# A change to a kernel

A Trainium2 kernel in raw Bass. Each change is traced through the code before it is run; then its result is given, and at the end why.

## The inputs

From the reference program:

~~~python
kernel_name = 'mk_cond_resid_d4_seqx_r4_f90f0a'
~~~

The reference program's inputs, by name, type and shape:

~~~text
x: float32 [4, 512, 256]
cond_8: float32 [4, 8]
L0_cond_weight: float32 [8, 256, 256]
L0_cond_mask: float32 [256, 256]
L0_cond_bias: float32 [256]
L1_cond_W_base: float32 [256, 256]
L1_cond_b_base: float32 [256]
L1_cond_As: float32 [8, 16, 256]
L1_cond_Bs: float32 [8, 256, 16]
L2_cond_W_up: float32 [8, 512, 256]
L2_cond_b_up: float32 [8, 512]
L2_cond_W_gate: float32 [8, 512, 256]
L2_cond_b_gate: float32 [8, 512]
L2_cond_W_down: float32 [8, 256, 512]
L2_cond_b_down: float32 [8, 256]
L3_cond_skill_gate: float32 [8, 256, 1024]
L3_cond_skill_up: float32 [8, 256, 1024]
L3_cond_skill_down: float32 [8, 1024, 256]
L3_cond_shared_gate: float32 [256, 1024]
L3_cond_shared_up: float32 [256, 1024]
L3_cond_shared_down: float32 [1024, 256]
~~~

## The kernel

This version passes the check below. Parts that the changes do not touch are left out, as marked.

~~~python
from contextlib import ExitStack
import concourse.bass as bass
from concourse import mybir
ALU = mybir.AluOpType
ACT = mybir.ActivationFunctionType
AX = mybir.AxisListType
F32 = mybir.dt.float32
F32R = mybir.dt.float32r
U32 = mybir.dt.uint32
P = 128
B, T, D = 4, 512, 256
KD = D // P
G = 8
H2 = 512
H3 = 1024
TOP_K = 2
W_SCALE = 1.0 / 12
LORA_SCALE = 32.0 / 16
RANK = 16
LIN0 = KD * P
DOWN0 = 2 * KD * P
UNIT = DOWN0 + D
CHUNK = 2
U2 = H2 // P
U3 = H3 // P
C2, C3 = U2 // CHUNK, U3 // CHUNK
RAW = 5
RING = 5
# ... lines 29 to 45 stand in the diff
C_BIAS0 = C_MASK + KD * D
C_BIAS1 = C_BIAS0 + KD
CONSTS = C_BIAS1 + KD
TAB = G + 1
BIAS2 = 2 * U2 + KD
def build(nc, tab, x, w0, consts, w2, bias2, w3, out):
    with ExitStack() as ctx:
        def sb(name, shape, dt=F32):
            return ctx.enter_context(nc.sbuf_tensor(name, shape, dt))
        def bank(name):
            return ctx.enter_context(nc.psum_tensor(name, [P, T], F32))
        def sem(name):
            return ctx.enter_context(nc.semaphore(name))
        tab_sb = sb("tab_sb", [P, B, TAB])
        cur = sb("cur", [P, TAB])
        ranked = sb("ranked", [P, B, G])
        expert_ids = sb("expert_ids", [P, B * G], U32)
        neg_max = sb("neg_max", [P, B])
        exps = sb("exps", [P, B, G])
        exp_sum = sb("exp_sum", [P, B])
        inv_sum = sb("inv_sum", [P, B])
        top_p = sb("top_p", [P, TOP_K, B])
        top_sum = sb("top_sum", [P, B])
        inv_top = sb("inv_top", [P, B])
        top_w = sb("top_w", [P, TOP_K, B])
        top_ws = sb("top_ws", [P, TOP_K, B])
        mix = sb("mix", [P, B, TOP_K])
        cur_mix = sb("cur_mix", [P, TOP_K])
        const_sb = sb("const_sb", [P, CONSTS])
        w0_raw = sb("w0_raw", [P, G, KD * D])
        w0_sum = sb("w0_sum", [P, KD * D])
        w0_h, w0_l = sb("w0_h", [P, KD, D], F32R), sb("w0_l", [P, KD, D], F32R)
        a_h, a_l = sb("a_h", [P, D], F32R), sb("a_l", [P, D], F32R)
        b_f = sb("b_f", [P, D])
        b_h, b_l = sb("b_h", [P, D], F32R), sb("b_l", [P, D], F32R)
        w1_f = sb("w1_f", [P, KD * D])
# ... lines 82 to 88 stand in the diff
        raw = sb("raw", [P, RAW, CHUNK * UNIT])
        ring_h, ring_l = sb("ring_h", [P, RING, UNIT], F32R), sb("ring_l", [P, RING, UNIT], F32R)
        shared_h, shared_l = sb("shared_h", [P, U3, UNIT], F32R), sb("shared_l", [P, U3, UNIT], F32R)
        act_out = sb("act_out", [P, 2, T])
        hid_f = sb("hid_f", [P, 2, T])
        hid_h, hid_l = sb("hid_h", [P, HID, T], F32R), sb("hid_l", [P, HID, T], F32R)
        act_ps = [bank(f"act_ps{i}") for i in range(2)]
        lin_ps = [bank(f"lin_ps{i}") for i in range(2)]
        aux_ps = [bank(f"aux_ps{i}") for i in range(KD)]
        out_ps = [bank(f"out_ps{i}") for i in range(KD)]
        tab_loaded, const_loaded = sem("tab_loaded"), sem("const_loaded")
        w0_loaded = [sem(f"w0_loaded{i}") for i in range(G // 2)]
        x_moved = sem("x_moved")
# ... lines 102 to 134 stand in the diff
            for k in range(KD):
                last = product(pe, act_ps[par][:, :], w_h[:, k * P:(k + 1) * P], w_l[:, k * P:(k + 1) * P],
                               m_h[:, k, :], m_l[:, k, :], k == 0, k == KD - 1)
            last.then_inc(act_ready, 1)
            if may_wait:
                pe.wait_ge(hid_done, n - 1)
            for k in range(KD):
                c = LIN0 + k * P
# ... lines 143 to 176 stand in the diff
            return ring_h[:, ring_pos(q), :], ring_l[:, ring_pos(q), :]
        def split_places(first, b, j, u, kind, i, q):
            buf, times = chunk_raw(first, b, j)
            h, l = unit_weights(kind, i, q)
            return raw[:, buf, u * UNIT:(u + 1) * UNIT], h, l, raw_loaded[buf], times
        def split_high(act, no, places, freed):
            src, h, _, loaded, times = places
            act.wait_ge(loaded, 16 * times)
            if freed is not None:
                act.wait_ge(down_done, freed)
            nc.scalar.activation(h, src, ACT.Copy).then_inc(weight_high, 1)
        def split_low(dve, no, places):
# ... lines 189 to 194 stand in the diff
                freed = unit_no(b, 0)
            else:
                freed = unit_no(b, streamed[q - RING]) + 1
            return split_no(b, q), split_places(LEAD, b, q // CHUNK, q % CHUNK, "ring", 0, q), freed
        def unit_activation(act, n, par, kind, i, may_wait):
            act.wait_ge(act_ready, n + 1)
            if may_wait:
                act.wait_ge(hid_done, n - 1)
            if kind == "layer2":
                nc.scalar.activation(act_out[:, par, :], act_ps[par][:, :], ACT.Silu,
                                     bias=bias2_sb[:, i:i + 1]).then_inc(act_done, 1)
            else:
# ... lines 207 to 220 stand in the diff
            dve.wait_ge(lin_ready, n + 1)
            if kind == "shared":
                ins = nc.vector.tensor_tensor(hid_f[:, par, :], act_out[:, par, :], lin_ps[par][:, :], ALU.mult)
            elif kind == "expert":
                e = i // U3
                ins = nc.vector.scalar_tensor_tensor(
                    out=hid_f[:, par, :], in0=act_out[:, par, :], scalar=cur_mix[:, e:e + 1],
                    in1=lin_ps[par][:, :], op0=ALU.mult, op1=ALU.mult)
            else:
                ins = nc.vector.scalar_tensor_tensor(
                    out=hid_f[:, par, :], in0=lin_ps[par][:, :], scalar=bias2_sb[:, U2 + i:U2 + i + 1],
                    in1=act_out[:, par, :], op0=ALU.add, op1=ALU.mult)
            ins.then_inc(hid_done, 1)
            dve.wait_ge(hid_done, n + 1)
            if may_wait:
                dve.wait_ge(down_done, n - (HID - 1))
            nc.vector.tensor_copy(hid_h[:, buf, :], hid_f[:, par, :]).then_inc(hid_high, 1)
            dve.wait_ge(hid_high, n + 1)
# ... lines 239 to 273 stand in the diff
                if s > 0:
                    dve.wait_ge(w0_step, W0_STEPS * b + s)
                if s == 0:
                    ins = nc.vector.tensor_scalar(w0_sum[:, :], w0_raw[:, 0, :], cur[:, 0:1], None, ALU.mult)
                elif s < G:
                    ins = nc.vector.scalar_tensor_tensor(
                        out=w0_sum[:, :], in0=w0_raw[:, s, :], scalar=cur[:, s:s + 1], in1=w0_sum[:, :],
                        op0=ALU.mult, op1=ALU.add)
                elif s == G:
                    ins = nc.vector.tensor_tensor(w0_sum[:, :], w0_sum[:, :],
                                                  const_sb[:, C_MASK:C_MASK + KD * D], ALU.mult)
                elif s == G + 1:
                    ins = nc.vector.tensor_copy(w0_h.rearrange("p k o -> p (k o)"), w0_sum[:, :])
                else:
# ... lines 288 to 319 stand in the diff
                if wait:
                    sp.wait_ge(weight_split, b * STREAMED + CHUNK * (first + j - RAW + 1))
                sp.dma_start(raw[:, buf, :], src).then_inc(raw_loaded[buf], 16)
# ... lines 323 to 329 stand in the diff
            load_layer2(0, 0, 0, 0)
# ... lines 331 to 336 stand in the diff
                    e3 = sp.value_load(expert_ids[0:1, bass.ds(b * G + e, 1)], min_val=0, max_val=G - 1)
# ... lines 338 to 371 stand in the diff
                            layer1_products(pe, b + 1)
# ... lines 373 to 400 stand in the diff
        GATE_NEG = 2 * B + 1
        @block.scalar
        def _(act):
            act.dma_start(x_f[:, :, :], x[:, 0, :, :]).then_inc(x_moved, 16)
            act.wait_ge(gate_step, GATE_NEG)
            for b in range(B):
                ins = nc.scalar.activation(exps[:, b, :], ranked[:, b, :], ACT.Exp, bias=neg_max[:, b:b + 1],
# ... lines 408 to 432 stand in the diff
                act.dma_start(x_f[:, :, :], x[:, bass.ds(b, 1), :, :]).then_inc(x_moved, 16)
            def store(b):
                for m in range(KD):
# ... lines 436 to 464 stand in the diff
        @block.vector
        def _(dve):
            step = 0
            def gate(ins):
# ... lines 469 to 474 stand in the diff
            dve.wait_ge(gate_step, step)
            for b in range(B):
                gate(nc.vector.max_index(expert_ids[:, b * G:(b + 1) * G], ranked[:, b, :], tab_sb[:, b, 0:G]))
            dve.wait_ge(gate_step, step)
# ... lines 479 to 552 stand in the diff
                            after_layer1(dve, b + 1)
                        if s == AT_L2_END:
                            after_layer2(dve, b + 1, unit_no(b, AT_L2_END - LAG))
                    if kind == "layer2" and i == 0:
                        dve.wait_ge(bias2_loaded, 16 * (b + 2))
# ... lines 558 to 584 stand in the diff
           L3_cond_shared_down):
    import numpy as np
    import concourse.bacc as bacc
    from concourse.bass_utils import run_bass_kernel_spmd
    def features_first(a):
        a = np.asarray(a)
        a = a.reshape(*a.shape[:-2], a.shape[-2] // P, P, a.shape[-1])
        return np.moveaxis(a, -2, -3)
    def columns(v):
        return features_first(np.asarray(v)[..., None])[..., 0]
    def units(into_act, linear, down):
        e, _, hidden = into_act.shape
        n = hidden // P
        def up(a):
            a = a.reshape(e, KD, P, n, P).transpose(0, 3, 2, 1, 4)
            return a.reshape(e, n, P, KD * P)
        packed = np.concatenate([up(into_act), up(linear), down.reshape(e, n, P, D)], axis=-1)
        packed = packed.reshape(e, n // CHUNK, CHUNK, P, UNIT).transpose(0, 1, 3, 2, 4)
        return packed.reshape(e * n // CHUNK, P, CHUNK * UNIT)
    def swap(a):
        return np.swapaxes(np.asarray(a), -1, -2)
    cond = np.asarray(cond_8)
    tab = np.concatenate([np.broadcast_to(cond[None], (P, B, G)),
                          np.repeat(cond.T, RANK, axis=0)[:, :, None]], axis=-1)
    consts = np.concatenate([
        np.asarray(L1_cond_As).reshape(G * RANK, D),
        np.asarray(L1_cond_Bs).transpose(0, 2, 1).reshape(G * RANK, D),
        features_first(swap(L1_cond_W_base)).reshape(P, KD * D),
        features_first(swap(L0_cond_mask)).reshape(P, KD * D),
        columns(L0_cond_bias), columns(L1_cond_b_base)], axis=1)
    arrays = {
        "tab": tab,
        "x": features_first(swap(x)).transpose(1, 0, 2, 3),
        "w0": features_first(swap(L0_cond_weight)).transpose(1, 0, 2, 3).reshape(P, G, KD * D),
        "consts": consts,
        "w2": units(swap(L2_cond_W_up), swap(L2_cond_W_gate), swap(L2_cond_W_down)),
        "bias2": np.concatenate([columns(L2_cond_b_up), columns(L2_cond_b_gate), columns(L2_cond_b_down)], axis=-1),
# ... lines 622 to 627 left out
    ins = [nc.dram_tensor(k, v.shape, mybir.dt.from_np(v.dtype), kind="ExternalInput").ap()
           for k, v in arrays.items()]
    out = nc.dram_tensor("out_dram", (P, B, KD, T), F32, kind="ExternalOutput").ap()
# ... lines 631 to 633 left out
    return np.ascontiguousarray(np.asarray(got).transpose(1, 3, 2, 0).reshape(B, T, D))
~~~

## The check

Each version is built for the chip and then run in the instruction-level simulator with its race detector on. The run must end, and the outputs must be finite and agree with the reference within bounds. A version can fail by a data race, a semaphore race, a deadlock, NaN or inf, wrong values, a read of memory that it has not written, or a refusal by the build. The simulator fills memory that was never written with NaN and refuses most reads of bytes that still belong to an earlier tile. The race detector takes semaphore waits and drains, with what follows from them, as order. Queue order serves between TensorE's matmuls and transposes, except in the row-tile case below; on another engine it does not order a compute instruction's write after an earlier compute instruction's read, whatever the distance. It also counts as data races, when nothing orders them, two engines on one PSUM bank and 32-partition quadrant, reads included; two matmuls from different row tiles of one tiling mode into one bank and quadrant; and two Pool instructions in which different Q7 cores both read or both write the same 16 partitions, the cores being counted from each operand's start partition. A wait on an engine's compute instruction covers its earlier compute instructions. Most reads of SBUF or PSUM bytes last written under another tensor's name are refused, padding included.

## Change 1, to the kernel above

~~~diff
--- before.py
+++ after.py
@@ -29,17 +29,21 @@
 LAG = 2
 HID = 4
 STREAM = (
-    [("shared", i) for i in range(U3)] + [("expert", i) for i in range(U3)]
-    + [("layer2", i) for i in range(U2)] + [("expert", U3 + i) for i in range(U3)]
+    [("shared", i) for i in range(U3)] + [("expert", i) for i in range(U3 + U3 // 2)]
+    + [("layer2", i) for i in range(U2)] + [("expert", i) for i in range(U3 + U3 // 2, 2 * U3)]
 )
 LAST_STREAM = [s for s in STREAM if s[0] != "layer2"]
 SLOTS = len(STREAM)
 STREAMED = U3 + U2 + U3
 CHUNKS = STREAMED // CHUNK
 assert STREAMED % RING == 0 and CHUNKS % RAW == 0 and SLOTS % HID == 0
-AT_EFF, AT_L0, AT_L1 = 3, 6, 10
-AT_X0 = 2
-AT_L2_END = U3 + U3 + U2 + LAG
+OWN_X = 4
+AT_COPY_X = 0
+AT_LOAD_X = 2
+AT_X0 = 4
+AT_B, AT_EFF, AT_L0, AT_L1 = 1, 4, 8, 12
+W0_AT = {0: range(0, 3), 1: range(3, 5), 2: range(5, 7), 3: range(7, 9), 4: range(9, G + 3)}
+AT_L2_END = STREAM.index(("layer2", U2 - 1)) + LAG + 1
 C_A, C_B = 0, D
 C_W = C_B + D
 C_MASK = C_W + KD * D
@@ -82,7 +86,7 @@
         w1_h, w1_l = sb("w1_h", [P, KD, D], F32R), sb("w1_l", [P, KD, D], F32R)
         bias2_sb = sb("bias2_sb", [P, BIAS2])
         x_f = sb("x_f", [P, KD, T])
-        xf_h, xf_l = sb("xf_h", [P, KD, T], F32R), sb("xf_l", [P, KD, T], F32R)
+        xf_h, xf_l = sb("xf_h", [P, 2, KD, T], F32R), sb("xf_l", [P, 2, KD, T], F32R)
         x_3 = sb("x_3", [P, KD, T])
         x3_h, x3_l = sb("x3_h", [P, KD, T], F32R), sb("x3_l", [P, KD, T], F32R)
         out_sb = sb("out_sb", [P, KD, T])
@@ -102,33 +106,54 @@
         bias2_loaded = sem("bias2_loaded")
         raw_loaded = [sem(f"raw_loaded{i}") for i in range(RAW)]
         gate_step, exp_done, mix_copied = sem("gate_step"), sem("exp_done"), sem("mix_copied")
-        a_split = sem("a_split")
-        cur_copied, b_step = sem("cur_copied"), sem("b_step")
-        w0_step, w1_step = sem("w0_step"), sem("w1_step")
-        eff_done, l0_done, l1_done = sem("eff_done"), sem("l0_done"), sem("l1_done")
+        a_high, a_split = sem("a_high"), sem("a_split")
+        cur_copied, b_scaled, b_high, b_split = sem("cur_copied"), sem("b_scaled"), sem("b_high"), sem("b_split")
+        w0_step = sem("w0_step")
+        w1_added, w1_high, w1_split = sem("w1_added"), sem("w1_high"), sem("w1_split")
+        eff_done, l0_done, l1_done, l2_half = sem("eff_done"), sem("l0_done"), sem("l1_done"), sem("l2_half")
         x_updated, x_high, x_split = sem("x_updated"), sem("x_high"), sem("x_split")
         x3_high, x3_split, x3_copied = sem("x3_high"), sem("x3_split"), sem("x3_copied")
         weight_high, weight_split = sem("weight_high"), sem("weight_split")
         act_ready, lin_ready = sem("act_ready"), sem("lin_ready")
         act_done, hid_done = sem("act_done"), sem("hid_done")
         hid_high, hid_split, down_done = sem("hid_high"), sem("hid_split"), sem("down_done")
-        out_ready = sem("out_ready")
+        out_half, out_ready = sem("out_half"), sem("out_ready")
         def unit_no(b, slot):
             return b * SLOTS + (U2 + slot)
         def split_no(b, q):
             return b * STREAMED + (U2 + U3 + q)
-        RING_UNITS = [s for s, (kind, _) in enumerate(STREAM) if kind != "shared"]
-        LAST_RING_UNITS = [s for s, (kind, _) in enumerate(LAST_STREAM) if kind != "shared"]
+        def update_no(b, step, k):
+            return b * (3 * KD) + ((step - 1) * KD + k)
+        def x_no(b, step, k):
+            return b * (4 * KD) + (step * KD + k)
         def ring_pos(q):
             return (U2 + q) % RING
         def chunk_raw(first, b, j):
             return (first + j) % RAW, b * (CHUNKS // RAW) + ((first + j) // RAW + 1)
         LEAD = C2 + C3
-        AUX_W = aux_ps[0]
         def product(pe, ps, w_h, w_l, m_h, m_l, first, last):
             nc.tensor.matmul(ps, w_h, m_h, start=first, stop=False)
             nc.tensor.matmul(ps, w_l, m_h, start=False, stop=False)
             return nc.tensor.matmul(ps, w_h, m_l, start=False, stop=last)
+        def products_by_chunk(pe, targets, x_h, x_l, x_first):
+            for k in range(KD):
+                pe.wait_ge(x_high, x_first + (k + 1))
+                for ps, w_h, w_l in targets:
+                    nc.tensor.matmul(ps, w_h(k), x_h[:, k, :], start=k == 0, stop=False)
+                    nc.tensor.matmul(ps, w_l(k), x_h[:, k, :], start=False, stop=False)
+                pe.wait_ge(x_split, x_first + (k + 1))
+                lasts = [nc.tensor.matmul(ps, w_h(k), x_l[:, k, :], start=False, stop=k == KD - 1)
+                         for ps, w_h, w_l in targets]
+            return lasts
+        def first_up_products(pe, n, par, w_h, w_l, x_h, x_l, x_first, may_wait):
+            if may_wait:
+                pe.wait_ge(act_done, n - 1)
+                pe.wait_ge(hid_done, n - 1)
+            act_last, lin_last = products_by_chunk(pe, [
+                (ps[par][:, :], lambda k, c=c: w_h[:, c + k * P:c + k * P + P], lambda k, c=c: w_l[:, c + k * P:c + k * P + P])
+                for ps, c in ((act_ps, 0), (lin_ps, LIN0))], x_h, x_l, x_first)
+            act_last.then_inc(act_ready, 1)
+            lin_last.then_inc(lin_ready, 1)
         def up_products(pe, n, par, w_h, w_l, m_h, m_l, may_wait):
             if may_wait:
                 pe.wait_ge(act_done, n - 1)
@@ -143,34 +168,39 @@
                 last = product(pe, lin_ps[par][:, :], w_h[:, c:c + P], w_l[:, c:c + P],
                                m_h[:, k, :], m_l[:, k, :], k == 0, k == KD - 1)
             last.then_inc(lin_ready, 1)
-        def down_products(pe, n, buf, w_h, w_l, banks, first, final):
+        def down_products(pe, n, buf, w_h, w_l, banks, first, final, half):
             pe.wait_ge(hid_split, n + 1)
             for m in range(KD):
                 c = DOWN0 + m * P
                 last = product(pe, banks[m][:, :], w_h[:, c:c + P], w_l[:, c:c + P],
                                hid_h[:, buf, :], hid_l[:, buf, :], first, final)
+                if final and m == 0:
+                    last.then_inc(half, 1)
             last.then_inc(down_done, 1)
-        def effective_products(pe, b):
-            pe.wait_ge(b_step, 3 * b + 3)
+        def effective_products(pe, b, ps):
+            pe.wait_ge(b_split, b + 1)
             for m in range(KD):
-                last = product(pe, AUX_W[:, m * D:(m + 1) * D], a_h[:, m * P:(m + 1) * P], a_l[:, m * P:(m + 1) * P],
+                last = product(pe, ps[:, m * D:(m + 1) * D], a_h[:, m * P:(m + 1) * P], a_l[:, m * P:(m + 1) * P],
                                b_h[:, :], b_l[:, :], True, True)
             last.then_inc(eff_done, 1)
-        def dense_products(pe, w_h, w_l, done):
+        def layer0_products(pe, b):
+            pe.wait_ge(w0_step, W0_STEPS * b + W0_STEPS)
+            pe.wait_ge(x_split, x_no(b, 0, KD))
+            pe.wait_ge(w1_added, b + 1)
             for m in range(KD):
                 for k in range(KD):
-                    last = product(pe, aux_ps[m][:, :], w_h[:, k, m * P:(m + 1) * P], w_l[:, k, m * P:(m + 1) * P],
-                                   xf_h[:, k, :], xf_l[:, k, :], k == 0, k == KD - 1)
-            last.then_inc(done, 1)
-        def layer0_products(pe, b):
-            pe.wait_ge(w0_step, W0_STEPS * b + W0_STEPS)
-            pe.wait_ge(x_split, 3 * b + 1)
-            pe.wait_ge(w1_step, 3 * b + 1)
-            dense_products(pe, w0_h, w0_l, l0_done)
+                    last = product(pe, aux_ps[m][:, :], w0_h[:, k, m * P:(m + 1) * P], w0_l[:, k, m * P:(m + 1) * P],
+                                   xf_h[:, 0, k, :], xf_l[:, 0, k, :], k == 0, k == KD - 1)
+                last.then_inc(l0_done, 1)
         def layer1_products(pe, b):
-            pe.wait_ge(w1_step, 3 * b + 3)
-            pe.wait_ge(x_split, 3 * b + 2)
-            dense_products(pe, w1_h, w1_l, l1_done)
+            pe.wait_ge(w1_split, b + 1)
+            pe.wait_ge(x_updated, update_no(b, 1, KD))
+            lasts = products_by_chunk(pe, [
+                (aux_ps[m][:, :], lambda k, m=m: w1_h[:, k, m * P:(m + 1) * P],
+                 lambda k, m=m: w1_l[:, k, m * P:(m + 1) * P]) for m in range(KD)],
+                xf_h[:, 1], xf_l[:, 1], x_no(b, 1, 0))
+            for last in lasts:
+                last.then_inc(l1_done, 1)
         def unit_weights(kind, i, q):
             if kind == "shared":
                 return shared_h[:, i, :], shared_l[:, i, :]
@@ -189,6 +219,10 @@
             src, h, l, _, _ = places
             dve.wait_ge(weight_high, no + 1)
             nc.vector.tensor_tensor(l, src, h.bitcast(F32), ALU.subtract).then_inc(weight_split, 1)
+        def lead_places(no):
+            if no < U2:
+                return split_places(0, 0, no // CHUNK, no % CHUNK, "layer2", no, no - U2)
+            return split_places(0, 0, no // CHUNK, no % CHUNK, "shared", no - U2, 0)
         def ring_job(b, q, streamed):
             slot = streamed[q]
             if q < RING:
@@ -207,14 +241,24 @@
                 nc.scalar.activation(act_out[:, par, :], act_ps[par][:, :],
                                      ACT.Gelu_apprx_tanh).then_inc(act_done, 1)
         def front_high(act, b, step, lead=False):
-            if step == 0:
-                act.wait_ge(x_moved, 16 * (1 + KD) * b + 16 - (0 if lead else 16 * KD))
-            else:
-                act.wait_ge(x_updated, 3 * b + step)
-            nc.scalar.activation(xf_h[:, :, :], x_f[:, :, :], ACT.Copy).then_inc(x_high, 1)
-        def enter_layer3(act, b):
-            act.wait_ge(x_updated, 3 * b + 3)
-            act.wait_ge(lin_ready, unit_no(b, 0))
+            for k in range(KD):
+                if step:
+                    act.wait_ge(x_updated, update_no(b, step, k) + 1)
+                elif lead:
+                    act.wait_ge(x_moved, 16)
+                elif k == 0:
+                    act.wait_ge(x_moved, 16 * (1 + KD) * b + 16 - 16 * KD)
+                nc.scalar.activation(xf_h[:, step % 2, k, :], x_f[:, k, :], ACT.Copy).then_inc(x_high, 1)
+        def scale_b(act, b):
+            act.wait_ge(cur_copied, b + 1)
+            nc.scalar.activation(b_f[:, :], const_sb[:, C_B:C_B + D], ACT.Copy, scale=cur[:, G:G + 1])\
+                .then_inc(b_scaled, 1)
+            act.wait_ge(b_scaled, b + 1)
+            nc.scalar.activation(b_h[:, :], b_f[:, :], ACT.Copy).then_inc(b_high, 1)
+        def high_w1(act, b):
+            act.wait_ge(w1_added, b + 1)
+            nc.scalar.activation(w1_h.rearrange("p k o -> p (k o)"), w1_f[:, :], ACT.Copy).then_inc(w1_high, 1)
+        def high_x3(act, b):
             nc.scalar.activation(x3_h[:, :, :], x_f[:, :, :], ACT.Copy).then_inc(x3_high, 1)
         def unit_hidden(dve, n, par, buf, kind, i, may_wait):
             dve.wait_ge(act_done, n + 1)
@@ -239,35 +283,33 @@
             nc.vector.tensor_tensor(hid_l[:, buf, :], hid_f[:, par, :], hid_h[:, buf, :].bitcast(F32),
                                     ALU.subtract).then_inc(hid_split, 1)
         def front_low(dve, b, step):
-            dve.wait_ge(x_high, 3 * b + step + 1)
-            nc.vector.tensor_tensor(xf_l[:, :, :], x_f[:, :, :], xf_h[:, :, :].bitcast(F32),
-                                    ALU.subtract).then_inc(x_split, 1)
-        def add_to_x(bias):
+            for k in range(KD):
+                dve.wait_ge(x_high, x_no(b, step, k) + 1)
+                nc.vector.tensor_tensor(xf_l[:, step % 2, k, :], x_f[:, k, :], xf_h[:, step % 2, k, :].bitcast(F32),
+                                        ALU.subtract).then_inc(x_split, 1)
+        def add_to_x(m, bias):
+            nc.vector.scalar_tensor_tensor(
+                out=x_f[:, m, :], in0=aux_ps[m][:, :], scalar=bias[:, m:m + 1], in1=x_f[:, m, :],
+                op0=ALU.add, op1=ALU.add).then_inc(x_updated, 1)
+        def after_layer0(dve, b):
             for m in range(KD):
-                last = nc.vector.scalar_tensor_tensor(
-                    out=x_f[:, m, :], in0=aux_ps[m][:, :], scalar=bias[:, m:m + 1], in1=x_f[:, m, :],
-                    op0=ALU.add, op1=ALU.add)
-            last.then_inc(x_updated, 1)
-        def after_layer0(dve, b):
-            dve.wait_ge(l0_done, b + 1)
-            add_to_x(const_sb[:, C_BIAS0:C_BIAS0 + KD])
+                dve.wait_ge(l0_done, KD * b + m + 1)
+                add_to_x(m, const_sb[:, C_BIAS0:C_BIAS0 + KD])
         def after_layer1(dve, b):
-            dve.wait_ge(l1_done, b + 1)
-            add_to_x(const_sb[:, C_BIAS1:C_BIAS1 + KD])
+            for m in range(KD):
+                dve.wait_ge(l1_done, KD * b + m + 1)
+                add_to_x(m, const_sb[:, C_BIAS1:C_BIAS1 + KD])
         def after_layer2(dve, b, used):
+            dve.wait_ge(l2_half, b + 1)
+            add_to_x(0, bias2_sb[:, 2 * U2:2 * U2 + KD])
             dve.wait_ge(down_done, used)
-            add_to_x(bias2_sb[:, 2 * U2:2 * U2 + KD])
+            add_to_x(1, bias2_sb[:, 2 * U2:2 * U2 + KD])
         def take_columns(dve, b):
             src = tab_sb[:, b, :] if isinstance(b, int) else tab_sb[:, bass.ds(b, 1), :]
             nc.vector.tensor_copy(cur[:, :], src).then_inc(cur_copied, 1)
-        def scale_b(dve, b):
-            dve.wait_ge(cur_copied, b + 1)
-            nc.vector.tensor_scalar(b_f[:, :], const_sb[:, C_B:C_B + D], cur[:, G:G + 1], LORA_SCALE,
-                                    ALU.mult, ALU.mult).then_inc(b_step, 1)
-            dve.wait_ge(b_step, 3 * b + 1)
-            nc.vector.tensor_copy(b_h[:, :], b_f[:, :]).then_inc(b_step, 1)
-            dve.wait_ge(b_step, 3 * b + 2)
-            nc.vector.tensor_tensor(b_l[:, :], b_f[:, :], b_h[:, :].bitcast(F32), ALU.subtract).then_inc(b_step, 1)
+        def low_b(dve, b):
+            dve.wait_ge(b_high, b + 1)
+            nc.vector.tensor_tensor(b_l[:, :], b_f[:, :], b_h[:, :].bitcast(F32), ALU.subtract).then_inc(b_split, 1)
         W0_STEPS = G + 3
         def w0_steps(dve, b, steps):
             for s in steps:
@@ -288,32 +330,38 @@
                     ins = nc.vector.tensor_tensor(w0_l.rearrange("p k o -> p (k o)"), w0_sum[:, :],
                                                   w0_h.rearrange("p k o -> p (k o)").bitcast(F32), ALU.subtract)
                 ins.then_inc(w0_step, 1)
-        def finish_w1(dve, b):
+        def add_w1(dve, b, ps):
             dve.wait_ge(eff_done, b + 1)
-            nc.vector.tensor_tensor(w1_f[:, :], AUX_W[:, :], const_sb[:, C_W:C_W + KD * D], ALU.add)\
-                .then_inc(w1_step, 1)
-            dve.wait_ge(w1_step, 3 * b + 1)
-            nc.vector.tensor_copy(w1_h.rearrange("p k o -> p (k o)"), w1_f[:, :]).then_inc(w1_step, 1)
-            dve.wait_ge(w1_step, 3 * b + 2)
+            nc.vector.scalar_tensor_tensor(
+                out=w1_f[:, :], in0=ps[:, :], scalar=LORA_SCALE, in1=const_sb[:, C_W:C_W + KD * D],
+                op0=ALU.mult, op1=ALU.add).then_inc(w1_added, 1)
+        def low_w1(dve, b):
+            dve.wait_ge(w1_high, b + 1)
             nc.vector.tensor_tensor(w1_l.rearrange("p k o -> p (k o)"), w1_f[:, :],
                                     w1_h.rearrange("p k o -> p (k o)").bitcast(F32), ALU.subtract)\
-                .then_inc(w1_step, 1)
-        def split_layer3_input(dve, b):
+                .then_inc(w1_split, 1)
+        def low_x3(dve, b):
             dve.wait_ge(x3_high, b + 1)
             nc.vector.tensor_tensor(x3_l[:, :, :], x_f[:, :, :], x3_h[:, :, :].bitcast(F32),
                                     ALU.subtract).then_inc(x3_split, 1)
-        def finish_batch(dve, used):
-            dve.wait_ge(down_done, used)
+        def copy_x3(dve):
+            nc.vector.tensor_copy(x_3[:, :, :], x_f[:, :, :]).then_inc(x3_copied, 1)
+        def finish_batch(dve, b, used):
             for m in range(KD):
+                if m == 0:
+                    dve.wait_ge(out_half, b + 1)
+                else:
+                    dve.wait_ge(down_done, used)
                 nc.vector.tensor_tensor(out_sb[:, m, :], out_ps[m][:, :], x_3[:, m, :], ALU.add)\
                     .then_inc(out_ready, 1)
         block = ctx.enter_context(nc.Block())
         @block.sync
         def _(sp):
             sp.dma_start(tab_sb[:, :, :], tab).then_inc(tab_loaded, 16)
-            sp.dma_start(const_sb[:, :], consts).then_inc(const_loaded, 16)
             for i in range(G // 2):
                 sp.dma_start(w0_raw[:, 2 * i:2 * i + 2, :], w0[:, 2 * i:2 * i + 2, :]).then_inc(w0_loaded[i], 16)
+                if i == 1:
+                    sp.dma_start(const_sb[:, :], consts).then_inc(const_loaded, 16)
             sp.wait_ge(gate_step, 2 * B)
             def load_chunk(first, b, j, src, wait):
                 buf, _ = chunk_raw(first, b, j)
@@ -323,7 +371,7 @@
             def load_layer2(first, b, j0, of):
                 e2 = sp.value_load(expert_ids[0:1, bass.ds(of * G, 1)], min_val=0, max_val=G - 1)
                 if first:
-                    sp.wait_ge(x_updated, 3 * of)
+                    sp.wait_ge(x_updated, update_no(of, 1, 0))
                 sp.dma_start(bias2_sb[:, :], bias2[bass.ds(e2, 1), :, :]).then_inc(bias2_loaded, 16)
                 for c in range(C2):
                     load_chunk(first, b, j0 + c, w2[bass.ds(e2 * C2 + c, 1), :, :], first > 0)
@@ -331,6 +379,7 @@
             for c in range(C3):
                 j = C2 + c
                 load_chunk(0, 0, j, w3[G * C3 + c, :, :], j >= RAW)
+            L2_AFTER = (1, C3 // 2 - 1)
             def load_pass(b, last):
                 j = 0
                 for e in range(TOP_K):
@@ -338,34 +387,36 @@
                     for c in range(C3):
                         load_chunk(LEAD, b, j, w3[bass.ds(e3 * C3 + c, 1), :, :], True)
                         j += 1
-                    if e == 0 and not last:
-                        load_layer2(LEAD, b, j, b + 1)
-                        j += C2
+                        if (e, c) == L2_AFTER and not last:
+                            load_layer2(LEAD, b, j, b + 1)
+                            j += C2
             with sp.Fori(0, B - 1) as b:
                 load_pass(b, False)
             load_pass(B - 1, True)
         @block.tensor
         def _(pe):
-            pe.wait_ge(a_split, 2)
-            effective_products(pe, 0)
+            pe.wait_ge(a_split, 1)
+            effective_products(pe, 0, out_ps[0])
             layer0_products(pe, 0)
             layer1_products(pe, 0)
-            pe.wait_ge(x_split, 3)
             for n in range(U2 + LAG):
                 if n < U2:
                     pe.wait_ge(weight_split, n + 1)
                     w = unit_weights("layer2", n, n - U2)
-                    up_products(pe, n, n % 2, *w, xf_h, xf_l, n >= 2)
+                    if n == 0:
+                        first_up_products(pe, n, n % 2, *w, xf_h[:, 0], xf_l[:, 0], x_no(0, 2, 0), False)
+                    else:
+                        up_products(pe, n, n % 2, *w, xf_h[:, 0], xf_l[:, 0], n >= 2)
                 if n >= LAG:
                     d = n - LAG
                     w = unit_weights("layer2", d, d - U2)
-                    down_products(pe, d, d % HID, *w, aux_ps, d == 0, d == U2 - 1)
+                    down_products(pe, d, d % HID, *w, aux_ps, d == 0, d == U2 - 1, l2_half)
             def one_pass(b, stream):
                 streamed = [s for s, (kind, _) in enumerate(stream) if kind != "shared"]
                 for s in range(len(stream) + LAG):
                     if stream is STREAM:
                         if s == AT_EFF:
-                            effective_products(pe, b + 1)
+                            effective_products(pe, b + 1, aux_ps[0])
                         if s == AT_L0:
                             layer0_products(pe, b + 1)
                         if s == AT_L1:
@@ -373,28 +424,36 @@
                     if s < len(stream):
                         kind, i = stream[s]
                         q = streamed.index(s) if kind != "shared" else 0
+                        w = unit_weights(kind, i, q)
+                        if s == OWN_X:
+                            pe.wait_ge(x3_split, b + 1)
+                        if kind == "layer2" and i == 0:
+                            pe.wait_ge(x_split, x_no(b + 1, 2, KD))
+                        if kind == "shared":
+                            pe.wait_ge(weight_split, U2 + i + 1)
+                        else:
+                            pe.wait_ge(weight_split, split_no(b, q) + 1)
                         if s == 0:
-                            pe.wait_ge(x3_split, b + 1)
-                            pe.wait_ge(weight_split, split_no(0, 0))
-                        if kind == "layer2" and i == 0:
-                            pe.wait_ge(x_split, 3 * (b + 1) + 3)
-                        if kind != "shared":
-                            pe.wait_ge(weight_split, split_no(b, q) + 1)
-                        front = kind == "layer2"
-                        up_products(pe, unit_no(b, s), s % 2, *unit_weights(kind, i, q),
-                                    xf_h if front else x3_h, xf_l if front else x3_l, True)
+                            first_up_products(pe, unit_no(b, s), s % 2, *w, xf_h[:, 1], xf_l[:, 1],
+                                              x_no(b, 3, 0), True)
+                        elif kind == "layer2":
+                            up_products(pe, unit_no(b, s), s % 2, *w, xf_h[:, 0], xf_l[:, 0], True)
+                        elif s < OWN_X:
+                            up_products(pe, unit_no(b, s), s % 2, *w, xf_h[:, 1], xf_l[:, 1], True)
+                        else:
+                            up_products(pe, unit_no(b, s), s % 2, *w, x3_h, x3_l, True)
                     if s >= LAG:
                         d = s - LAG
                         kind, i = stream[d]
                         q = streamed.index(d) if kind != "shared" else 0
+                        w = unit_weights(kind, i, q)
                         if d == 0:
                             pe.wait_ge(x3_copied, b + 1)
                         if kind == "layer2":
-                            down_products(pe, unit_no(b, d), (U2 + d) % HID, *unit_weights(kind, i, q),
-                                          aux_ps, i == 0, i == U2 - 1)
+                            down_products(pe, unit_no(b, d), (U2 + d) % HID, *w, aux_ps, i == 0, i == U2 - 1, l2_half)
                         else:
-                            down_products(pe, unit_no(b, d), (U2 + d) % HID, *unit_weights(kind, i, q),
-                                          out_ps, d == 0, d == len(stream) - 1)
+                            down_products(pe, unit_no(b, d), (U2 + d) % HID, *w, out_ps, d == 0,
+                                          d == len(stream) - 1, out_half)
             with pe.Fori(0, B - 1) as b:
                 one_pass(b, STREAM)
             one_pass(B - 1, LAST_STREAM)
@@ -408,25 +467,23 @@
                                            accum_out=exp_sum[:, b:b + 1])
             ins.then_inc(exp_done, 1)
             front_high(act, 0, 0, lead=True)
-            def lead_high(no):
-                if no < U2:
-                    places = split_places(0, 0, no // CHUNK, no % CHUNK, "layer2", no, no - U2)
-                else:
-                    places = split_places(0, 0, no // CHUNK, no % CHUNK, "shared", no - U2, 0)
-                split_high(act, no, places, None)
+            def lead_high(*nos):
+                for no in nos:
+                    split_high(act, no, lead_places(no), None)
+            act.wait_ge(const_loaded, 16)
+            nc.scalar.activation(a_h[:, :], const_sb[:, C_A:C_A + D], ACT.Copy).then_inc(a_high, 1)
+            scale_b(act, 0)
+            high_w1(act, 0)
             front_high(act, 0, 1)
-            lead_high(0)
-            lead_high(1)
+            lead_high(0, 1)
             front_high(act, 0, 2)
-            lead_high(2)
-            lead_high(3)
+            lead_high(2, 3, 4)
             act.wait_ge(bias2_loaded, 16)
             for n in range(U2):
                 unit_activation(act, n, n % 2, "layer2", n, n >= 2)
-                lead_high(U2 + 2 * n)
-                lead_high(U2 + 2 * n + 1)
-            def next_batch(b):
-                nc.scalar.activation(x_3[:, :, :], x_f[:, :, :], ACT.Copy).then_inc(x3_copied, 1)
+                lead_high(U2 + 1 + n)
+            front_high(act, 0, 3)
+            lead_high(*range(2 * U2 + 1, U2 + U3))
             def load_x(b):
                 act.wait_ge(x3_copied, b)
                 act.wait_ge(x3_split, b)
@@ -436,29 +493,34 @@
                     act.wait_ge(out_ready, KD * b + m + 1)
                     dst = out[:, b, m, :] if isinstance(b, int) else out[:, bass.ds(b, 1), m, :]
                     act.dma_start(dst, out_sb[:, m, :]).then_inc(x_moved, 16)
-            enter_layer3(act, 0)
-            next_batch(0)
             def one_pass(b, stream):
                 streamed = [s for s, (kind, _) in enumerate(stream) if kind != "shared"]
                 for s, (kind, i) in enumerate(stream):
-                    if stream is STREAM:
-                        if s == AT_X0:
-                            front_high(act, b + 1, 0)
-                        if s == AT_L0 + 1:
-                            front_high(act, b + 1, 1)
-                        if s == AT_L1 + 1:
-                            front_high(act, b + 1, 2)
                     if kind == "layer2" and i == 0:
                         act.wait_ge(bias2_loaded, 16 * (b + 2))
                     unit_activation(act, unit_no(b, s), s % 2, kind, i, True)
                     if s + 2 in streamed:
                         split_high(act, *ring_job(b, streamed.index(s + 2), streamed))
+                    if s == AT_COPY_X:
+                        high_x3(act, b)
+                    if stream is STREAM:
+                        if s == AT_B:
+                            scale_b(act, b + 1)
+                        if s == AT_LOAD_X:
+                            load_x(b + 1)
+                        if s == AT_X0:
+                            front_high(act, b + 1, 0)
+                        if s == AT_EFF + 1:
+                            high_w1(act, b + 1)
+                        if s == AT_L0 + 1:
+                            front_high(act, b + 1, 1)
+                        if s == AT_L1 + 1:
+                            front_high(act, b + 1, 2)
+                        if s == AT_L2_END:
+                            front_high(act, b + 1, 3)
             with act.Fori(0, B - 1) as b:
-                load_x(b + 1)
                 one_pass(b, STREAM)
-                enter_layer3(act, b + 1)
                 store(b)
-                next_batch(b + 1)
             one_pass(B - 1, LAST_STREAM)
             store(B - 1)
             act.wait_ge(x_moved, 16 * (1 + KD) * B)
@@ -469,6 +531,27 @@
                 nonlocal step
                 ins.then_inc(gate_step, 1)
                 step += 1
+            def weigh_experts():
+                nonlocal step
+                dve.wait_ge(exp_done, 1)
+                gate(nc.vector.reciprocal(inv_sum[:, :], exp_sum[:, :]))
+                dve.wait_ge(gate_step, step)
+                for k in range(TOP_K):
+                    gate(nc.vector.tensor_tensor(top_p[:, k, :], exps[:, :, k], inv_sum[:, :], ALU.mult))
+                dve.wait_ge(gate_step, step)
+                gate(nc.vector.tensor_tensor(top_sum[:, :], top_p[:, 0, :], top_p[:, 1, :], ALU.add))
+                dve.wait_ge(gate_step, step)
+                gate(nc.vector.reciprocal(inv_top[:, :], top_sum[:, :]))
+                dve.wait_ge(gate_step, step)
+                for k in range(TOP_K):
+                    gate(nc.vector.tensor_tensor(top_w[:, k, :], top_p[:, k, :], inv_top[:, :], ALU.mult))
+                dve.wait_ge(gate_step, step)
+                gate(nc.vector.tensor_scalar(top_ws[:, :, :], top_w[:, :, :], W_SCALE, None, ALU.mult))
+                dve.wait_ge(gate_step, step)
+                for k in range(TOP_K):
+                    gate(nc.vector.scalar_tensor_tensor(
+                        out=mix[:, :, k], in0=top_w[:, k, :], scalar=1.0 - W_SCALE, in1=top_ws[:, k, :],
+                        op0=ALU.mult, op1=ALU.add))
             dve.wait_ge(tab_loaded, 16)
             for b in range(B):
                 gate(nc.vector.max(ranked[:, b, :], tab_sb[:, b, 0:G]))
@@ -479,74 +562,49 @@
             gate(nc.vector.tensor_scalar(neg_max[:, :], ranked[:, :, 0], -1.0, None, ALU.mult))
             assert step == GATE_NEG
             take_columns(dve, 0)
-            dve.wait_ge(exp_done, 1)
-            gate(nc.vector.reciprocal(inv_sum[:, :], exp_sum[:, :]))
-            dve.wait_ge(gate_step, step)
-            for k in range(TOP_K):
-                gate(nc.vector.tensor_tensor(top_p[:, k, :], exps[:, :, k], inv_sum[:, :], ALU.mult))
-            dve.wait_ge(gate_step, step)
-            gate(nc.vector.tensor_tensor(top_sum[:, :], top_p[:, 0, :], top_p[:, 1, :], ALU.add))
-            dve.wait_ge(gate_step, step)
-            gate(nc.vector.reciprocal(inv_top[:, :], top_sum[:, :]))
-            dve.wait_ge(gate_step, step)
-            for k in range(TOP_K):
-                gate(nc.vector.tensor_tensor(top_w[:, k, :], top_p[:, k, :], inv_top[:, :], ALU.mult))
-            dve.wait_ge(gate_step, step)
-            gate(nc.vector.tensor_scalar(top_ws[:, :, :], top_w[:, :, :], W_SCALE, None, ALU.mult))
-            dve.wait_ge(gate_step, step)
-            for k in range(TOP_K):
-                gate(nc.vector.scalar_tensor_tensor(
-                    out=mix[:, :, k], in0=top_w[:, k, :], scalar=1.0 - W_SCALE, in1=top_ws[:, k, :],
-                    op0=ALU.mult, op1=ALU.add))
-            mix_steps = step
-            dve.wait_ge(const_loaded, 16)
-            nc.vector.tensor_copy(a_h[:, :], const_sb[:, C_A:C_A + D]).then_inc(a_split, 1)
-            dve.wait_ge(a_split, 1)
-            nc.vector.tensor_tensor(a_l[:, :], const_sb[:, C_A:C_A + D], a_h[:, :].bitcast(F32), ALU.subtract)\
-                .then_inc(a_split, 1)
-            scale_b(dve, 0)
-            front_low(dve, 0, 0)
+            def lead_low(*nos):
+                for no in nos:
+                    split_low(dve, no, lead_places(no))
+            dve.wait_ge(cur_copied, 1)
             for i in range(G // 2):
                 dve.wait_ge(w0_loaded[i], 16)
                 w0_steps(dve, 0, range(2 * i, 2 * i + 2))
-                if i == 0:
-                    finish_w1(dve, 0)
+                if i == 1:
+                    front_low(dve, 0, 0)
+                    dve.wait_ge(a_high, 1)
+                    nc.vector.tensor_tensor(a_l[:, :], const_sb[:, C_A:C_A + D], a_h[:, :].bitcast(F32),
+                                            ALU.subtract).then_inc(a_split, 1)
+                    low_b(dve, 0)
             w0_steps(dve, 0, range(G, W0_STEPS))
+            add_w1(dve, 0, out_ps[0])
+            low_w1(dve, 0)
             after_layer0(dve, 0)
             front_low(dve, 0, 1)
-            def lead_low(no):
-                if no < U2:
-                    places = split_places(0, 0, no // CHUNK, no % CHUNK, "layer2", no, no - U2)
-                else:
-                    places = split_places(0, 0, no // CHUNK, no % CHUNK, "shared", no - U2, 0)
-                split_low(dve, no, places)
-            lead_low(0)
-            lead_low(1)
+            lead_low(0, 1)
             after_layer1(dve, 0)
             front_low(dve, 0, 2)
-            lead_low(2)
-            lead_low(3)
+            lead_low(2, 3, 4)
             dve.wait_ge(bias2_loaded, 16)
             for n in range(U2):
                 unit_hidden(dve, n, n % 2, n % HID, "layer2", n, False)
                 if n < U2 - 1:
-                    lead_low(U2 + 2 * n)
-                    lead_low(U2 + 2 * n + 1)
+                    lead_low(U2 + 1 + n)
             after_layer2(dve, 0, U2)
-            split_layer3_input(dve, 0)
-            lead_low(U2 + U3 - 2)
-            lead_low(U2 + U3 - 1)
-            dve.wait_ge(gate_step, mix_steps)
-            W0_AT = {0: range(0, 3), 1: range(3, 6), 2: range(6, 9), 3: range(9, W0_STEPS)}
+            front_low(dve, 0, 3)
+            copy_x3(dve)
+            lead_low(*range(2 * U2, U2 + U3))
+            weigh_experts()
+            dve.wait_ge(gate_step, step)
             def one_pass(b, stream):
                 streamed = [s for s, (kind, _) in enumerate(stream) if kind != "shared"]
                 src = mix[:, b, :] if isinstance(b, int) else mix[:, bass.ds(b, 1), :]
                 nc.vector.tensor_copy(cur_mix[:, :], src).then_inc(mix_copied, 1)
                 if stream is STREAM:
                     take_columns(dve, b + 1)
-                    scale_b(dve, b + 1)
                 for s, (kind, i) in enumerate(stream):
                     if stream is STREAM:
+                        if s == AT_EFF + 1:
+                            add_w1(dve, b + 1, aux_ps[0])
                         if s == AT_L0 + 1:
                             after_layer0(dve, b + 1)
                         if s == AT_L1 + 1:
@@ -558,27 +616,35 @@
                     if kind == "expert" and i == 0:
                         dve.wait_ge(mix_copied, b + 1)
                     unit_hidden(dve, unit_no(b, s), s % 2, (U2 + s) % HID, kind, i, True)
-                    if stream is STREAM:
-                        if s in W0_AT:
-                            w0_steps(dve, b + 1, W0_AT[s])
-                        if s == AT_X0 + 2:
-                            front_low(dve, b + 1, 0)
-                        if s == AT_EFF:
-                            finish_w1(dve, b + 1)
-                        if s == AT_L0 + 1:
-                            front_low(dve, b + 1, 1)
-                        if s == AT_L1 + 1:
-                            front_low(dve, b + 1, 2)
                     if s + 2 in streamed:
                         no, places, _ = ring_job(b, streamed.index(s + 2), streamed)
                         split_low(dve, no, places)
+                    if s == AT_COPY_X + 1:
+                        low_x3(dve, b)
+                    if stream is STREAM:
+                        if s == 0:
+                            dve.wait_ge(cur_copied, b + 2)
+                        if s in W0_AT:
+                            w0_steps(dve, b + 1, W0_AT[s])
+                        if s == AT_B + 1:
+                            low_b(dve, b + 1)
+                        if s == AT_X0 + 1:
+                            front_low(dve, b + 1, 0)
+                        if s == AT_EFF + 2:
+                            low_w1(dve, b + 1)
+                        if s == AT_L0 + 2:
+                            front_low(dve, b + 1, 1)
+                        if s == AT_L1 + 2:
+                            front_low(dve, b + 1, 2)
+                        if s == AT_L2_END:
+                            front_low(dve, b + 1, 3)
             with dve.Fori(0, B - 1) as b:
                 one_pass(b, STREAM)
-                split_layer3_input(dve, b + 1)
-                finish_batch(dve, unit_no(b, SLOTS))
+                finish_batch(dve, b, unit_no(b, SLOTS))
+                copy_x3(dve)
             one_pass(B - 1, LAST_STREAM)
             dve.wait_ge(x_moved, 16 * (B + KD * (B - 1)))
-            finish_batch(dve, unit_no(B - 1, len(LAST_STREAM)))
+            finish_batch(dve, B - 1, unit_no(B - 1, len(LAST_STREAM)))
 def kernel(x, cond_8, L0_cond_weight, L0_cond_mask, L0_cond_bias, L1_cond_W_base, L1_cond_b_base, L1_cond_As,
            L1_cond_Bs, L2_cond_W_up, L2_cond_b_up, L2_cond_W_gate, L2_cond_b_gate, L2_cond_W_down, L2_cond_b_down,
            L3_cond_skill_gate, L3_cond_skill_up, L3_cond_skill_down, L3_cond_shared_gate, L3_cond_shared_up,
~~~

### Trace

1. Hunks, in order.
 - `xf_h`/`xf_l` gain a two-slot axis.
 - New semaphores: a_high, b_*, w1_*, l2_half, out_half. New numbering: update_no, x_no.
 - PE gains `products_by_chunk` and `first_up_products`; lead effective products go to out_ps[0], later ones to aux_ps[0].
 - ACT takes the b scaling and the w1 high part; it loses the `x_3` copy and `enter_layer3`.
 - DVE gains `copy_x3`, per-chunk adds, and per-half `finish_batch`.
 - SP moves the consts load and the layer2 load.
 - The three one_pass bodies are rescheduled.

2. Space. Does the doubled `xf` fit?
 - Small router tensors total 780 bytes; const_sb 6160; w0_raw 16384; w0_sum 2048; w0_h/l 4096; a 2048; b 3072; w1 6144; bias2_sb 40.
 - x_f 4096; xf 16384; x_3 4096; x3 8192; out_sb 4096; raw 30720; ring 30720; shared 49152; act_out and hid_f 8192; hid_h/l 16384.
 - The sum is 212804 bytes. The Trainium skill's SBUF page gives about 208 KiB usable, 212992 bytes, so 188 bytes remain. Rounding each tensor up to 32 bytes adds 16+28+5·16+24+16+24 = 188, which still fits exactly.
 - PSUM stays at eight banks.

3. Stream and loads.
 - U3=8, U2=4, SLOTS=28, STREAMED=20, CHUNKS=10. Slots 8..19 are experts 0..11, so six chunks precede layer2.
 - `L2_AFTER = (1, C3 // 2 - 1)` is (1,1): four chunks of e=0 plus two of e=1, also six. The orders agree.
 - bias2 overwrite: `sp.wait_ge(x_updated, update_no(of, 1, 0))` with of=b+1 is 6(b+1), every update of batch b, including its last bias use.

4. Lead splits. ACT does 0,1 / 2,3,4 / 5..8 / 9..11; DVE does 0,1 / 2,3,4 / 5..7 / 8..11. Both go in number order, so each weight_high and weight_split count names one unit. Lead chunk 5 waits for weight_split 2, reached early. PE slot 0 waits for U2+1=5, and unit 4 is split already.

5. Lead PSUM. out_ps[0] holds the effective product; `add_w1` reads it. Could a down product of slot 0 collide? PE waits `x3_copied` at d=0, and the lead `copy_x3` follows add_w1 on DVE. Layer 0 also waits w1_added. Closed.

6. aux_ps in a pass.
 - Effective products at PE s=4 follow slot 0's x_high waits, which stand behind both step-3 updates; those read aux_ps.
 - Layer 0 at s=8 waits w1_added. Layer 1 waits `update_no(b, 1, KD)`. Layer2 downs follow the step-2 x_split wait.
 - l2_half fires after aux_ps[0]'s last product; DVE then reads bank 0 while PE writes aux_ps[1], another bank.

7. x_f on DVE. Each add overwrites x_f[:, m] that front_low read earlier. DVE queue order gives no cover, but x_split feeds PE and l0_done/l1_done/l2_half come back, each after both chunks' x_split. High reads are covered through x_high.

8. xf slots. Step 3 writes slot 1, used by units 0..3; step 1 of the next batch rewrites it after PE s=8, through l0_done and x_updated. Slot 0 is rewritten by step 2 after l1_done, behind layer 0 in PE order. Closed by `act.wait_ge(x_updated, update_no(b, step, k) + 1)`.

9. x_moved. Batch 1's front_high(0) waits 48+16−32=32: lead load plus load 1. Batch 2 waits 80 = 16·3+32. These totals need every issued DMA, so no partial mix meets them. The last DVE wait is 160 = 4 loads + 6 stores. load_x waits x3_copied and x3_split, covering the x_f readers.

10. Deadlock? ACT scales b at s=1, DVE low_b at s=2, PE effective at 4, add_w1 at DVE 5, high_w1 at ACT 5, low_w1 at 6, layer 0 at 8, adds at 9, front_low at 10, layer 1 at 12, adds at 13, layer2 from 20. AT_L2_END=26 waits down_done for slot 23, which PE issues at s=25. Every producer precedes its waiter.

11. Removed block: `next_batch` ran on ACT as `nc.scalar.activation(x_3[:, :, :], x_f[:, :, :], ACT.Copy)` after `store(b)`, and store held `act.wait_ge(out_ready, KD * b + m + 1)`. That put the overwrite of `x_3` behind both finish reads. The new DVE loop is:
 `finish_batch(dve, b, unit_no(b, SLOTS))`
 `copy_x3(dve)`.

12. Is the new copy ordered after those reads? For b=0, finish_batch waits out_half 1, reads x_3[:, 0, :], waits down_done, reads x_3[:, 1, :] and increments out_ready to 2. The next DVE instruction is `nc.vector.tensor_copy(x_3[:, :, :], x_f[:, :, :])`, writing both chunks. copy_x3 holds no wait. No DVE line waits on out_ready; only ACT's store does, and nothing from ACT returns before the copy. The down_done wait between the halves is on PE, which does not depend on either x_3 read. So a DVE write follows a DVE read of the same bytes with queue order only, which the check does not count. The write can be flagged against both halves, certainly against m=1.

13. Other DVE overwrites.
 - hid_f[par] two units on is covered by the self-wait `dve.wait_ge(hid_done, n + 1)` of the unit between.
 - cur and cur_mix are rewritten after later self-waits.
 - In the loop out_sb is rewritten after x_high, which is behind the x_moved count including the former store; the last rewrite is behind the DVE wait of 160.
 - The lead copy_x3 has no earlier x_3 reader.

14. Ranking. Build, lead and pass 0 look sound. The first fault expected is the unordered write of x_3 by copy_x3 after finish_batch at the end of pass 0, present on every schedule. In queue execution values would probably stay right, so the forecast is a data race report rather than wrong values.

Verdict before the run: it fails with a data race (chance of passing: 6 in 100).

### Result

The version was refused by the build.

~~~text
AssertionError: ran out of SBUF while allocating tensor hid_l (dt.float32r[128, 4, 512]); need 8192B, have 8032B (base=221312, top=229344)
  line 697, in kernel: build(nc, *ins, out)
  line 98, in build: hid_h, hid_l = sb("hid_h", [P, HID, T], F32R), sb("hid_l", [P, HID, T], F32R)
  line 58, in sb: return ctx.enter_context(nc.sbuf_tensor(name, shape, dt))
~~~

## Trying a fix

The message says `hid_l` needs 8192 bytes with 8032 left between base 221312 and top 229344: 160 short. The doubled `xf_h`/`xf_l` axis, 8192 bytes more, set it off. Step 2's padded sum is 212992; 221312 + 8192 − 212992 leaves 16512 bytes below the tensors, not 16384, and top is 32 under 229376: exactly those 160. A repair must free 160 bytes and keep both slots. `b_f` is scratch, dead before `add_w1` fills `w1_f`, so `w1_f[:, 0:D]` can hold it, freeing 1024 bytes without extra waits; trimming router tensors would touch more lines. The message also hides what steps 11 and 12 found: `copy_x3` overwrites `x_3` after `finish_batch` with queue order only. A DVE wait on `out_ready` supplies that order.

~~~diff
--- before.py
+++ after.py
@@ -81,5 +81,4 @@
         w0_h, w0_l = sb("w0_h", [P, KD, D], F32R), sb("w0_l", [P, KD, D], F32R)
         a_h, a_l = sb("a_h", [P, D], F32R), sb("a_l", [P, D], F32R)
-        b_f = sb("b_f", [P, D])
         b_h, b_l = sb("b_h", [P, D], F32R), sb("b_l", [P, D], F32R)
         w1_f = sb("w1_f", [P, KD * D])
@@ -252,8 +251,8 @@
         def scale_b(act, b):
             act.wait_ge(cur_copied, b + 1)
-            nc.scalar.activation(b_f[:, :], const_sb[:, C_B:C_B + D], ACT.Copy, scale=cur[:, G:G + 1])\
+            nc.scalar.activation(w1_f[:, 0:D], const_sb[:, C_B:C_B + D], ACT.Copy, scale=cur[:, G:G + 1])\
                 .then_inc(b_scaled, 1)
             act.wait_ge(b_scaled, b + 1)
-            nc.scalar.activation(b_h[:, :], b_f[:, :], ACT.Copy).then_inc(b_high, 1)
+            nc.scalar.activation(b_h[:, :], w1_f[:, 0:D], ACT.Copy).then_inc(b_high, 1)
         def high_w1(act, b):
             act.wait_ge(w1_added, b + 1)
@@ -310,5 +309,5 @@
         def low_b(dve, b):
             dve.wait_ge(b_high, b + 1)
-            nc.vector.tensor_tensor(b_l[:, :], b_f[:, :], b_h[:, :].bitcast(F32), ALU.subtract).then_inc(b_split, 1)
+            nc.vector.tensor_tensor(b_l[:, :], w1_f[:, 0:D], b_h[:, :].bitcast(F32), ALU.subtract).then_inc(b_split, 1)
         W0_STEPS = G + 3
         def w0_steps(dve, b, steps):
@@ -642,4 +641,5 @@
                 one_pass(b, STREAM)
                 finish_batch(dve, b, unit_no(b, SLOTS))
+                dve.wait_ge(out_ready, KD * b + KD)
                 copy_x3(dve)
             one_pass(B - 1, LAST_STREAM)
~~~

Freeing 1024 bytes against a shortage of 160 leaves 864. Both reads of the scaled b precede `b_split`, hence `eff_done` and `add_w1`; the next `scale_b` follows `w1_split`, `l1_done` and the step-2 `x_updated` waits, so the alias is ordered. After batch b, `out_ready` totals KD·b + KD, all from earlier DVE instructions, so the new wait cannot deadlock. The remaining risk is another race in the large reschedule, none of which has run yet. Chance of passing: 80 in 100.

The patched version passed the check.

The pass shows that the patched version builds and meets every part of the check; it was not run on a chip. The patch cures the shortage: both `xf` slots stay, and the b scratch gives up storage of its own. The `out_ready` wait orders `copy_x3` after both finish reads. No run had the larger room without that wait, so its need is not proven.

## Why change 1 failed

The build allocates every tensor by the allocator's own limits, of which the message prints the top; the rounded figure of about 208 KiB on the SBUF page of the Trainium skill does not decide. The rounding to 32 bytes, and so the start at 16512, is inferred. Before the change the same tensors took 8192 bytes less. For the second fault, a DVE write after a DVE read needs a semaphore wait or a drain in the check.

On a chip. The build refuses this version, so no program exists and nothing reaches a chip.

The trace in hindsight. Step 2 went wrong: "The sum is 212804 bytes" is right and so is the rounding of 188, but "which still fits exactly" treats "about 208 KiB" as an exact limit. A total with zero bytes to spare against a rounded figure should have been carried forward as the leading risk. Step 14's "Build, lead and pass 0 look sound" dropped it.

Steps 11 and 12 named a second fault. The refused version never ran, and the patched version already has the wait, so no run reported the race. Step 14 ranked this fault first, although a refusal by the build precedes any race.

To carry over. When a change enlarges SBUF tensors in a nearly full kernel, treat a total that only just meets the approximate 208 KiB as a likely refusal, since the build here came out 160 bytes short.
